# A change to a kernel

A Trainium2 kernel in raw Bass. Each change is traced through the code before it is run; then its result is given, and at the end why.

## The inputs

The reference program's inputs, by name, type and shape:

~~~text
x: float32 [2, 1024, 256]
ctx_1024: float32 [2, 64, 256]
mask_BxSxS2_bk1: bool [2, 1024, 64]
L0_attn_w_q: float32 [16, 256, 64]
L0_attn_w_k: float32 [16, 256, 64]
L0_attn_w_v: float32 [16, 256, 64]
L0_attn_w_o: float32 [1024, 256]
L0_xattn_W_kv: float32 [256, 512]
L0_xattn_b_kv: float32 [512]
L0_xattn_W_q: float32 [256, 256]
L0_xattn_b_q: float32 [256]
L0_xattn_W1: float32 [256, 1024]
L0_xattn_b1: float32 [1024]
L0_xattn_W2: float32 [1024, 256]
L0_xattn_b2: float32 [256]
L0_ffn_Wr: float32 [256, 8]
L0_ffn_br: float32 [8]
L0_ffn_W1: float32 [8, 256, 1024]
L0_ffn_b1: float32 [8, 1024]
L0_ffn_W2: float32 [8, 1024, 256]
L0_ffn_b2: float32 [8, 256]
L1_attn_W_qkv: float32 [256, 768]
L1_attn_b_qkv: float32 [768]
L1_attn_W_proj: float32 [256, 256]
L1_attn_b_proj: float32 [256]
L1_xattn_wq: float32 [256, 256]
L1_xattn_wk: float32 [256, 256]
L1_xattn_wv: float32 [256, 256]
L1_xattn_wo: float32 [256, 256]
L1_ffn_clip_x: float32 [1]
L1_ffn_clip_down: float32 [1]
L1_ffn_w_gate: float32 [704, 256]
L1_ffn_w_up: float32 [704, 256]
L1_ffn_w_down: float32 [256, 704]
~~~

## The kernel

This version passes the check below. Parts that the changes do not touch are left out, as marked.

~~~python
from contextlib import ExitStack
import concourse.bass as bass
from concourse import mybir
F32 = mybir.dt.float32
FR = mybir.dt.float32r
BF = mybir.dt.bfloat16
U8 = mybir.dt.uint8
I32 = mybir.dt.int32
ALU = mybir.AluOpType
ACT = mybir.ActivationFunctionType
AX = mybir.AxisListType
B, S, D, T = 2, 1024, 256, 2048
NT = T // 128
EPS = 1e-5
MAGIC = 12582912.0
# ... lines 16 to 24 stand in the diff
              "f_hpr f_sm f_par f_s1 f_res f_hp dve").split()
class Count:
    def __init__(self, sem):
        self.sem, self.n = sem, 0
    def up(self):
        self.n += 1
        return self.n
def pump(steps, n):
    for _ in range(n):
        while steps:
            try:
                next(steps[0])
                break
            except StopIteration:
                steps.pop(0)
class Work:
    def __init__(self):
        self.parts, self.left = [], 0
    def add(self, steps, n):
# ... lines 44 to 52 left out
def program(nc, A, out):
    ctx = ExitStack()
    with ctx:
        s = {n: ctx.enter_context(nc.semaphore(n)) for n in SEMAPHORES}
        def sb(c, name, shape, dt=F32):
            return c.enter_context(nc.sbuf_tensor(name, shape, dt))
        PS = ctx.enter_context(nc.psum_tensor("PS", [128, 8, 512], F32))
        def mm(e, o, l, r, start, stop, shared=False):
            return e.matmul(o, l, r, start=start, stop=stop, skip_group_check=shared)
        def mm3(e, o, l, r, first, last, shared=False):
            (lh, ll), (rh, rl) = l, r
            mm(e, o, lh, rh, first, False, shared)
            mm(e, o, ll, rh, False, False, shared)
            return mm(e, o, lh, rl, False, last, shared)
        kp = "(k p) n -> p k n"
        ident = sb(ctx, "ident", [128, 128])
        X = sb(ctx, "X", [128, NT, D])
        cols = sb(ctx, "cols", [128, A["cols"].shape[1]])
        st_s = sb(ctx, "st_s", [128, NT, 6])
        st_a = sb(ctx, "st_a", [128, NT, 2])
# ... lines 73 to 93 stand in the diff
        c.close()
        rows = sb(ctx, "rows", [128, 5, D])
        ones = sb(ctx, "ones", [128, 128])
        xh, xl = sb(ctx, "xh", [128, 2, T], FR), sb(ctx, "xl", [128, 2, T], FR)
# ... lines 98 to 101 left out
        V1 = sb(ctx, "s_V", [128, 8, 16, 32])
# ... lines 103 to 107 left out
        c_aT = sb(cm, "c_aT", [128, T])
        m_wr = sb(cm, "m_wr", [128, 2, 8])
        m_wrh, m_wrl = sb(cm, "m_wrh", [128, 2, 8], FR), sb(cm, "m_wrl", [128, 2, 8], FR)
        m_b2 = sb(cm, "m_b2", [8, D])
        m_L, m_D, m_G = (sb(cm, f"m_{x}", [128, NT, 8]) for x in ("L", "D", "G"))
        m_sc = sb(cm, "m_sc", [128, 8, NT])
        c = ExitStack()
        c_wq, c_wqh, c_wql = sb(c, "c_wq", [128, 2, D]), sb(c, "c_wqh", [128, 2, D], FR), sb(c, "c_wql", [128, 2, D], FR)
        c_wkv = sb(c, "c_wkv", [128, 2, 512])
# ... lines 117 to 124 stand in the diff
        R_M, N_F, LAG = 4, 8, 2
        m_g0 = [sb(c, f"m_g{i}", [128, 512]) for i in range(R_M)]
        m_gh = [sb(c, f"m_gh{i}", [128, 512], FR) for i in range(R_M)]
        m_gl = [sb(c, f"m_gl{i}", [128, 512], FR) for i in range(R_M)]
        gT = c_aT[0:8, :]
        c.close()
        cm.close()
        f_w = [sb(ctx, f"f_w{i}", [128, 6, D]) for i in range(2)]
        f_ws = sb(ctx, "f_ws", [128, 3, 14])
# ... lines 134 to 185 left out
        def norm_steps(e, own, tiles, waits):
# ... lines 187 to 234 left out
        R = [slice(0, 64), slice(64, 128)]
        ROW = [slice(64, 65), slice(0, 1)]
        N_G = 128
# ... lines 238 to 241 left out
        Y_B = ((7, 6, 3, 2), (2, 3, 4, 5))
# ... lines 243 to 245 left out
        def pe_l0(e):
            def turned(b):
                for i in range(4):
                    j0 = 8 * b + 2 * i
# ... lines 250 to 298 left out
            def totals(n, half, bk):
                e.wait_ge(s["a_add"], 14 * (n + 1))
                for a in range(2):
                    t = mm(e, PS[64 * a:64 * a + 64, bk, :], a_one[:, :],
                           a_sum[2 * (n % 2) + a][:, half * 512:half * 512 + 512], True, True)
                t.then_inc(s["a_dn"], 1)
            def first_pair(n, b):
# ... lines 306 to 329 stand in the diff
            first_pair(0, 0)
            for b in range(B):
                n0, m = 8 * b, 0
                for v in range(32):
                    q, j, js = v // 8, v % 8, slice((v % 8) * 128, (v % 8 + 1) * 128)
# ... lines 335 to 344 left out
                    t.then_inc(s["a_vp"], 1)
                    if m < 16 and (v >= 10 and v % 5 < 4 if b else v % 3 != 1):
                        natural(n0, m)
                        m += 1
# ... lines 349 to 355 stand in the diff
                    a, k = t // 8, t % 8
                    if x == 0:
                        e.wait_ge(s["a_ve"], 32 * (b + 1))
                        e.wait_ge(s["a_zero"], 12)
# ... lines 360 to 365 left out
                    ks, ms = slice(k * 128, (k + 1) * 128), list(maxima_at(t)) if nxt else []
# ... lines 367 to 393 left out
                for f in range(N_G * (b + 1) - 4, N_G * (b + 1) - 2):
                    weigh(f)
                weigh(N_G * (b + 1) - 2)
# ... lines 397 to 402 stand in the diff
                    totals(n0 + 7, half, half)
                if b == 0:
# ... lines 405 to 411 stand in the diff
                    e.wait_ge(s["t_tr"], 4 * b + i + 1)
                    e.activation(a_xh[:, :, i * 256:i * 256 + 256], PS[:, 4 + i % 2, :].rearrange("p (k n) -> p k n", k=2),
                                 ACT.Copy).then_inc(s["t_xh"], 1)
            def proj(n, u, bk):
                i, cs = n % 2, slice((u % 2) * 512, (u % 2) * 512 + 512)
                e.wait_ge(s["a_pj"], 4 * n + u + 1)
                for a in range(2):
                    if u < 2:
                        ins = e.activation(KH[i][a][R[a], cs], PS[R[a], bk, :], ACT.Copy)
                    else:
                        ins = e.activation(QS[i][a][R[a], cs], PS[R[a], bk, :], ACT.Copy, scale=0.125)
                ins.then_inc(s["a_qk"], 1)
            def query(n, a):
# ... lines 425 to 443 left out
            for b in range(B):
# ... lines 445 to 453 left out
                for x in range(N_G):
# ... lines 455 to 472 left out
                    if nxt and t in (8, 12):
                        query(n + 1, t // 12)
                    if nxt and t == 14:
                        max_rows(n + 1)
                emptied(16 * b + 15)
# ... lines 478 to 483 stand in the diff
                    h = a_xh[:, :, i * 256:i * 256 + 256]
                    e.wait_ge(s["t_xh"], 4 * b + i + 1)
                    e.tensor_tensor(a_xl[:, :, i * 256:i * 256 + 256], PS[:, 4 + i % 2, :].rearrange("p (k n) -> p k n", k=2),
                                    h.bitcast(F32), ALU.subtract).then_inc(s["t_xl"], 1)
            def low(n, u, bk):
                i, cs = n % 2, slice((u % 2) * 512, (u % 2) * 512 + 512)
                e.wait_ge(s["a_qk"], 4 * n + u + 1)
                for a in range(2):
                    if u < 2:
                        ins = e.tensor_tensor(KL[i][a][R[a], cs], PS[R[a], bk, :], KH[i][a][R[a], cs].bitcast(F32),
                                              ALU.subtract)
                    else:
                        ins = e.scalar_tensor_tensor(QS[i][a][R[1 - a], cs], PS[R[a], bk, :], 0.125,
# ... lines 497 to 509 left out
            def inverse(n, half, bk):
                for c in range(2):
                    r = PS[:, bk, c * 256:c * 256 + 256]
                    e.wait_ge(s["a_dn"], 2 * n + half + 1)
                    e.reciprocal(r, r).then_inc(own.sem, 1)
                    t = own.up()
                    yield
                z = a_Z[:, n % 8, half * 512:half * 512 + 512]
                e.wait_ge(own.sem, t)
# ... lines 519 to 532 stand in the diff
            e.wait_ge(s["a_wp"], 1)
            e.tensor_tensor(a_wl[:, :], a_wr[:, :], a_wh[:, :].bitcast(F32), ALU.subtract).then_inc(s["a_wp"], 1)
            turned(0)
            first_pair(0)
            for b in range(B):
                n0 = 8 * b
# ... lines 539 to 545 stand in the diff
                    for u in ((0, 1), (2,), (3,))[t] if nxt and t < 3 else ():
                        low(n + 1, u, U_B[u])
                    ms = list(maxima_at(t)) if nxt else []
                    for m in ms[:2]:
# ... lines 550 to 552 left out
                    if x >= 16 and t in (8, 9, 13, 14):
                        pump([quotient], 2 if t in (8, 13) else 1)
                    for m in ms[2:]:
                        maximum(n + 1, m)
# ... lines 557 to 565 stand in the diff
                    hi, lo = VW[q][:, 0:512], VW[q][:, 512:1024]
                    if q == 0:
                        e.wait_ge(s["a_vr"], 64 * (b + 1))
                    if b and q == 0:
                        e.wait_ge(s["a_s"], 2 * N_G)
                    e.tensor_copy(hi, a_wv[:, q, :]).then_inc(s["a_vw"], 1)
                    e.wait_ge(s["a_vw"], 2 * (4 * b + q) + 1)
                    e.tensor_tensor(lo, a_wv[:, q, :], hi.bitcast(F32), ALU.subtract).then_inc(s["a_vw"], 1)
# ... lines 574 to 609 left out
        def sp_l0(e):
            def tokens(g):
# ... lines 612 to 625 left out
            for n in range(16):
# ... lines 627 to 639 left out
                for a in range(2):
                    e.dma_start(QM[i][a][ROW[a], :].bitcast(F32),
                                a_mh[8 * a:8 * a + 8, i, :].bitcast(F32)).then_inc(s[f"row{i}"], 16)
                if n == 7:
                    e.wait_ge(s["a_pv"], N_G)
                    e.wait_ge(s["a_add"], 112)
# ... lines 646 to 651 stand in the diff
        last_of = {x: 8 * (1 + max(i for i, jb in enumerate(jobs) if jb[0] == x)) for x in range(-1, 8)}
# ... lines 653 to 665 left out
        for g in range(4):
# ... lines 667 to 669 left out
            at(n + 2, "gated bias", g, 1)
        for x in range(-1, 6):
            at(last_of[x] + LAG, "weights", x)
# ... lines 673 to 679 stand in the diff
                    who = "m_gT" if what[0] == "gates turned" else "m_b7"
                    count[who] += 1
                    b7_free[what] = before
                    before = b7[what] = (who, count[who])
# ... lines 684 to 752 stand in the diff
                    ex, g = jobs[jb]
                    W, cs, fs = Ws[(ex + 1) % 2], slice(g * 512, g * 512 + 512), slice(f * 128, f * 128 + 128)
                    if f == 0:
                        e.wait_ge(s["m_w2"], 2 * (ex + 2))
# ... lines 757 to 766 left out
                    t.then_inc(s["m_a"], 1)
                m = n - LAG
                if 0 <= m < N_SEQ:
                    jb, f = divmod(m, N_F)
# ... lines 771 to 776 stand in the diff
                        o = PS[:, 2 * (jb % 2) + q // 2, (q % 2) * 256:(q % 2) * 256 + 256]
                        l = slice(q * 128, q * 128 + 128)
# ... lines 779 to 784 stand in the diff
                    who, v = b7_free[what]
                    e.wait_ge(s[who], v)
                    if what[0] == "turn":
                        _, turn, g, half = what
# ... lines 789 to 806 left out
                    else:
                        _, g, half = what
                        who, v = b7["gates turned", g]
                        e.wait_ge(s[who], v)
                        e.wait_ge(s["c_l2"], 32)
                        for q in range(2):
                            j = 4 * g + 2 * half + q
                            t = mm(e, PS[:, 7, q * 256:(q + 1) * 256], gT[:, j * 128:(j + 1) * 128], m_b2[:, :], True, True)
# ... lines 815 to 845 stand in the diff
                    ex, r = jobs[jb][0], n % R_M
                    func, bcol = (ACT.Gelu, C_B1 + f) if ex < 0 else (ACT.Relu, C_MB1 + 8 * ex + f)
                    e.wait_ge(s["m_a"], n + 1)
                    if n >= R_M:
                        e.wait_ge(s["m_y"], n - R_M + 1)
                    e.activation(m_gh[r][:, :], PS[:, 4 + n % 3, :], func, bias=cols[:, bcol:bcol + 1]).then_inc(s["m_gh"], 1)
# ... lines 852 to 857 stand in the diff
                        e.wait_ge(s["m_p7"], b7_pe[what])
                        e.activation(xh[:, :, j * 128:(j + 2) * 128], PS[:, 7, :].rearrange("p (k n) -> p k n", k=2),
                                     ACT.Copy).then_inc(s["m_h7"], 1)
                    elif what[0] == "gates turned":
                        e.wait_ge(s["m_p7"], b7_pe[what])
# ... lines 863 to 865 left out
        def gate_steps(e, own, h):
            js = slice(8 * h, 8 * h + 8)
# ... lines 868 to 939 left out
            e.tensor_tensor(gt, dd, bc(GG), ALU.mult).then_inc(own.sem, 1)
            t = own.up()
            yield
            e.wait_ge(own.sem, t)
# ... lines 944 to 986 stand in the diff
                e.wait_ge(s["m_y"], 8 * jb + 8)
                for q in range(4):
                    j = 4 * g + q
                    ps = PS[:, 2 * (jb % 2) + q // 2, (q % 2) * 256:(q % 2) * 256 + 256]
                    if ex < 0:
                        e.wait_ge(s["c_xb"], j + 1)
                        e.tensor_tensor(X[:, j, :], ps, X[:, j, :], ALU.add).then_inc(s["m_fin"], 1)
# ... lines 994 to 1000 left out
            for n in range(max(plan) + 1):
# ... lines 1002 to 1004 left out
                    e.tensor_tensor(m_gl[r][:, :], m_g0[r][:, :], m_gh[r][:, :].bitcast(F32), ALU.subtract).then_inc(s["m_gl"], 1)
                m = n - LAG
                if 0 <= m < N_SEQ:
# ... lines 1008 to 1011 left out
                    if f == N_F - 1:
# ... lines 1013 to 1018 stand in the diff
                        slow.add(norm_steps(e, own, tiles, {j: xat[j] for j in tiles}), 25)
                    elif what[0] == "turn":
                        j = 4 * what[2] + 2 * what[3]
                        h = xh[:, :, j * 128:(j + 2) * 128]
                        e.wait_ge(s["m_h7"], turns[what])
# ... lines 1024 to 1041 left out
                for i in range(10 if slow.left else 7 if 0 in gated else 9):
                    if slow.left:
                        slow.step()
                    if gates.left and (i % 2 == 0 or not slow.left):
                        gates.step()
# ... lines 1047 to 1059 stand in the diff
                e.tensor_tensor(W["w1l"][:, :, :], raw1[:, :, :], W["w1h"][:, :, :].bitcast(F32),
                                ALU.subtract).then_inc(s["m_w1"], 1)
                e.wait_ge(s["m_r2"], 16 * (k + 1))
                e.tensor_copy(W["w2h"][:, :, :], raw2[:, :, :]).then_inc(s["m_w2"], 1)
                e.wait_ge(s["m_w2"], 2 * k + 1)
# ... lines 1065 to 1070 left out
                e.tensor_tensor(X[:, j, :], X[:, j, :], rows[:, 1, :], ALU.add).then_inc(s["c_xb"], 1)
            split(1)
            for n in sorted(plan):
                for what in plan[n]:
                    if what[0] == "weights":
                        split(what[1] + 3)
                    elif what[0] == "prepare":
                        e.wait_ge(s["m_y"], last_of[-1])
                        for i, (hi, lo) in enumerate(((s_vh, s_vl), (s_wh, s_wl))):
                            e.wait_ge(s["s_wrl"], 16 * (i + 1))
                            e.tensor_copy(hi[:, :], s_wr[:, :]).then_inc(s["s_w"], 1)
                            e.wait_ge(s["s_w"], 2 * i + 1)
# ... lines 1083 to 1095 stand in the diff
                    e.wait_ge(s["m_w1"], 2 * k)
                e.dma_start(raw1[:, :, :], w1.rearrange(kp, p=128)).then_inc(s["m_r1"], 16)
                if k:
                    e.wait_ge(s["m_w2"], 2 * k)
                e.dma_start(raw2[:, :, :], w2.rearrange(kp, p=128)).then_inc(s["m_r2"], 16)
# ... lines 1101 to 1146 left out
        count = {"s_b7": 0, "s_nr": 0, "t_xl": 16, "x_ql": 0}
        for what in order:
# ... lines 1149 to 1163 left out
        def turned(e, i, bk):
# ... lines 1165 to 1169 left out
        def project(e, j0, bk):
            for i in range(2):
                b, j = divmod(j0 + i, 8)
                for g in range(2):
                    t = mm(e, PS[:, bk, i * 256:i * 256 + 256], Zs[b][:, g, j * 128:(j + 1) * 128], s_wp[:, g, :], g == 0, g == 1)
            return t
        def query(e, g, m, bk):
            cs, ms = slice(g * 512, g * 512 + 512), slice(m * 128, m * 128 + 128)
# ... lines 1178 to 1513 left out
                    e.tensor_copy(s_wh[:, :], s_wr[:, :]).then_inc(s["s_w"], 1)
                    e.wait_ge(s["s_w"], 2 * g + 3)
                    e.tensor_tensor(s_wl[:, :], s_wr[:, :], s_wh[:, :].bitcast(F32), ALU.subtract).then_inc(s["s_w"], 1)
# ... lines 1517 to 2081 left out
    bq, bk = i["L1_attn_b_qkv"][0:256], i["L1_attn_b_qkv"][256:512]
# ... lines 2083 to 2124 left out
~~~

## The check

Each version is built for the chip and then run in the instruction-level simulator with its race detector on. The run must end, and the outputs must be finite and agree with the reference within bounds. A version can fail by a data race, a semaphore race, a deadlock, NaN or inf, wrong values, a read of memory that it has not written, or a refusal by the build. The simulator fills memory that was never written with NaN and refuses most reads of bytes that still belong to an earlier tile.

## Change 1, to the kernel above

~~~diff
--- before.py
+++ after.py
@@ -16,9 +16,9 @@
 IR = [128] * 5 + [64]
 C_BK, C_BQ, C_B1, C_MB1, C_LQ, C_LK = 0, 2, 4, 12, 76, 80
 SEMAPHORES = ("normed io0 io1 io2 io3 t_xl a_max t_tr a_wp a_pj a_low a_cp a_mhd a_nz a_n a_rw a_exp a_z a_pv a_add a_dn "
-              "a_wo a_ve a_yd a_y ident a_vw a_vp a_zero row0 row1 a_s t_xh a_qk a_wr a_vr cols c_l1 c_kv c_wqs c_qe c_q "
-              "c_kT c_sub c_s c_E c_e0 c_aT c_vd c_et c_ol c_o m_w2 m_g0 m_a m_gl m_fin m_y m_gate c_l2 m_p7 c_exp c_oh "
-              "m_gh m_h7 m_gT c_l0 rows c_xb m_b7 m_r1 m_w1 m_r2 s_wrl s_w s_z1 s_wpl s_g0 s_g1 s_g2 s_g3 s_n s_exp s_i "
+              "a_y a_wo a_ve a_yd c_kT c_qe c_vd ident a_vw a_vp a_zero row0 row1 a_s t_xh a_qk a_wr rows c_kv a_vr cols "
+              "c_l1 c_l0 c_l2 c_wqs c_q c_s c_sub c_exp c_E c_e0 c_et c_aT c_o c_oh c_ol m_fin m_w2 m_g0 m_a m_gl m_y "
+              "m_gate m_p7 m_gh m_h7 m_gT c_xb m_b7 m_r1 m_w1 m_r2 s_wrl s_w s_z1 s_wpl s_g0 s_g1 s_g2 s_g3 s_n s_exp s_i "
               "s_st s_b7 s_za s_pv s_red x_lk x_lv x_pl s_zm s_p7 s_ip x_qh s_hi s_zd0 s_zd1 s_mhd f_l0 f_l1 f_iv f_qv "
               "x_ql s_nr s_xb x_lq x_lh x_K0 x_K1 x_lm f_qp x_fp x_ev x_z x_lo x_zT x_o x_n0 x_n1 x_t x_min x_s x_q x_ft "
               "x_sub x_ex x_res f_max x_rcp x_mx f_dv f_sp f_xr f_xq f_xt f_h f_gu f_hq f_y f_yp f_cl f_e4 f_sil f_up f_hr "
@@ -73,21 +73,22 @@
         st_r = sb(ctx, "st_r", [128, 5, NT])
         c = ExitStack()
         a_V = sb(c, "a_V", [128, 8, 1024])
-        a_Z = sb(c, "a_Z", [128, 8, S])
         QS = [[sb(c, f"a_QS{i}{j}", [128, S], FR) for j in range(2)] for i in range(2)]
         KH = [[sb(c, f"a_KH{i}{j}", [128, S], FR) for j in range(2)] for i in range(2)]
         QM = [[sb(c, f"a_QM{i}{j}", [128, S], FR) for j in range(2)] for i in range(2)]
         KL = [[sb(c, f"a_KL{i}{j}", [128, S], FR) for j in range(2)] for i in range(2)]
+        a_sum = [sb(c, f"a_sum{i}", [128, S]) for i in range(4)]
+        a_one = sb(c, "a_one", [128, 64])
+        a_nm = sb(c, "a_nm", [128, 2, 16])
+        a_mh = sb(c, "a_mh", [16, 2, 128], FR)
+        sb(c, "a_gap", [128, 32])
+        a_Z = sb(c, "a_Z", [128, 8, S])
         N_P = 5
         a_P = sb(c, "a_P", [128, N_P, S])
         a_wo = a_P[:, 3:5, :].rearrange("p a (c n) -> p (a c) n", n=D)
         a_wv = a_P[:, 0:2, :].rearrange("p a (c n) -> p (a c) n", n=512)
-        a_sum = [sb(c, f"a_sum{i}", [128, S]) for i in range(4)]
         a_wr = sb(c, "a_wr", [128, 512])
         a_wh, a_wl = sb(c, "a_wh", [128, 512], FR), sb(c, "a_wl", [128, 512], FR)
-        a_one = sb(c, "a_one", [128, 64])
-        a_nm = sb(c, "a_nm", [128, 2, 16])
-        a_mh = sb(c, "a_mh", [16, 2, 128], FR)
         with ExitStack() as c1:
             a_xh, a_xl = sb(c1, "a_xh", [128, 2, S], FR), sb(c1, "a_xl", [128, 2, S], FR)
         a_wo1 = sb(c, "a_wo1", [128, 8, D])
@@ -117,8 +118,9 @@
         c_ct = sb(c, "c_ct", [128, 2, 128])
         c_kT = sb(c, "c_kT", [128, 2, 128])
         c_v = sb(c, "c_v", [128, D])
-        c_qT = sb(c, "c_qT", [128, 2, T])
         c_sm = sb(c, "c_sm", [128, 3, NT])
+        c_qT = [V1[:, 4:8, :, :].rearrange("p a h n -> p (a h n)").rearrange("p (k n) -> p k n", k=2),
+                sb(c, "c_qT1", [128, 2, S])]
         c_E = V1[:, 0:4, :, :].rearrange("p a h n -> p (a h n)").rearrange("p (j n) -> p j n", n=128)
         c.close()
         c = ExitStack()
@@ -306,24 +308,45 @@
                 e.wait_ge(s["a_z"], 32 * b)
                 for u, bk in enumerate(F_B):
                     proj(n, u, bk)
-            def project(b):
-                e.wait_ge(s["a_wo"], 16 * (b + 1))
-                if b == 0:
-                    e.wait_ge(s["a_ve"], 64)
-                else:
-                    e.wait_ge(s["a_exp"], 4 * N_G)
-                    e.wait_ge(s["a_z"], 64)
-                wo = (a_wo, a_wo1)[b]
-                for j0 in (0, 4):
-                    for ps in (range(7), (7,)):
-                        e.wait_ge(s["a_nz"], 16 * b + (14 if len(ps) > 1 else 15 + j0 // 4))
-                        for j in range(j0, j0 + 4):
-                            if j >= 4 and len(ps) > 1:
-                                e.wait_ge(s["a_yd"], 8 * b + j - 3)
-                            for p in ps:
-                                t = mm(e, PS[:, Y_B[b][j % 4], 0:256], a_Z[:, p, j * 128:(j + 1) * 128], wo[:, p, :], p == 0, p == 7)
-                            if p == 7:
-                                t.then_inc(s["a_y"], 1)
+            def out_tile(b, j, ps):
+                for p in ps:
+                    t = mm(e, PS[:, Y_B[b][j % 4], 0:256], a_Z[:, p, j * 128:(j + 1) * 128], (a_wo, a_wo1)[b][:, p, :],
+                           p == 0, p == 7)
+                if p == 7:
+                    t.then_inc(s["a_y"], 1)
+            def project_first():
+                e.wait_ge(s["a_wo"], 16)
+                e.wait_ge(s["a_ve"], 64)
+                e.wait_ge(s["a_nz"], 16)
+                for j in range(8):
+                    if j >= 4:
+                        e.wait_ge(s["a_yd"], j - 3)
+                    out_tile(0, j, range(8))
+            def project_last():
+                e.wait_ge(s["a_wo"], 32)
+                e.wait_ge(s["a_z"], 64)
+                e.wait_ge(s["t_xl"], 12)
+                e.wait_ge(s["a_nz"], 30)
+                for j in range(4):
+                    out_tile(1, j, range(7))
+                context_keys(e)
+                e.wait_ge(s["a_nz"], 31)
+                for j in range(4):
+                    out_tile(1, j, (7,))
+                e.wait_ge(s["a_nz"], 32)
+                for j in range(4, 8):
+                    e.wait_ge(s["a_yd"], 8 + j - 3)
+                    out_tile(1, j, range(8))
+                    if j == 4:
+                        for i, bk in enumerate((0, 1, 6, 0)):
+                            if i == 2:
+                                e.wait_ge(s["c_kT"], 1)
+                            if i == 3:
+                                e.wait_ge(s["c_qe"], 1)
+                            context_query(e, i // 2, i % 2, bk)
+                    if j == 5:
+                        e.wait_ge(s["c_vd"], 1)
+                        context_scores(e, 0, 7)
             e.wait_ge(s["ident"], 16)
             turned(0)
             e.wait_ge(s["t_xl"], 4)
@@ -349,7 +372,7 @@
                     if v == 25 + 5 * b:
                         rows_turned(n0)
                 if b:
-                    project(0)
+                    project_first()
                 for x in range(N_G):
                     g, n, t = N_G * b + x, n0 + x // 16, x % 16
                     nxt = n + 1 < n0 + 8
@@ -397,6 +420,12 @@
                 weigh(N_G * (b + 1) - 1)
                 if b == 0:
                     turned(1)
+                else:
+                    e.wait_ge(s["normed"], 8)
+                    for i in range(4):
+                        if i >= 2:
+                            e.wait_ge(s["t_xl"], 8 + i - 1)
+                        context_tokens(e, i, 4 + i % 2)
                 e.wait_ge(s["a_max"], N_G * (b + 1))
                 e.wait_ge(s["a_mhd"], n0 + 8)
                 for half in range(2):
@@ -405,7 +434,7 @@
                     e.wait_ge(s["t_xl"], 8)
                     e.wait_ge(s["a_nz"], 14)
                     first_pair(8, 1)
-            project(1)
+            project_last()
         def act_l0(e):
             def turned(b):
                 for i in range(4):
@@ -478,6 +507,8 @@
                 if b == 0:
                     turned(1)
                     first_pair(8)
+            for i in range(4):
+                context_tokens_high(e, i, 4 + i % 2)
         def dve_l0(e, own):
             def turned(b):
                 for i in range(4):
@@ -519,14 +550,12 @@
                 e.wait_ge(s["a_z"], 4 * n + 4)
                 e.tensor_tensor(z, z, PS[:, bk, :], ALU.mult).then_inc(s["a_nz"], 1)
                 yield
-            def project(b):
-                for jj in range(8 * b, 8 * b + 8):
-                    e.wait_ge(s["a_y"], jj + 1)
-                    e.scalar_tensor_tensor(X[:, jj, :], X[:, jj, :], 2.0, PS[:, Y_B[b][jj % 4], 0:256],
-                                           ALU.mult, ALU.add).then_inc(s["a_yd"], 1)
-                    if jj % 4 == 3:
-                        pump([norm_steps(e, own, list(range(jj - 3, jj + 1)),
-                                         {i: (s["a_yd"], i + 1) for i in range(jj - 3, jj + 1)})], 99)
+            def out_tile(b, jj):
+                e.wait_ge(s["a_y"], jj + 1)
+                e.scalar_tensor_tensor(X[:, jj, :], X[:, jj, :], 2.0, PS[:, Y_B[b][jj % 4], 0:256],
+                                       ALU.mult, ALU.add).then_inc(s["a_yd"], 1)
+            def norm(j0):
+                return norm_steps(e, own, list(range(j0, j0 + 4)), {i: (s["a_yd"], i + 1) for i in range(j0, j0 + 4)})
             e.memset(a_one[:, :], 1.0)
             e.wait_ge(s["a_wr"], 16)
             e.tensor_copy(a_wh[:, :], a_wr[:, :]).then_inc(s["a_wp"], 1)
@@ -539,7 +568,10 @@
                 for m in range(16):
                     maximum(n0, m)
                 if b:
-                    project(0)
+                    for j in range(8):
+                        out_tile(0, j)
+                        if j % 4 == 3:
+                            pump([norm(j - 3)], 99)
                 for x in range(N_G):
                     n, t = n0 + x // 16, x % 16
                     nxt = n + 1 < n0 + 8
@@ -557,9 +589,27 @@
                 if b == 0:
                     turned(1)
                     first_pair(8)
+                else:
+                    for i in range(4):
+                        context_tokens_low(e, i, 4 + i % 2)
                 for half in range(2):
                     pump([inverse(n0 + 7, half, half)], 3)
-            project(1)
+            e.wait_ge(s["rows"], 16)
+            e.wait_ge(s["c_kv"], 2)
+            e.tensor_tensor(c_v[:, :], PS[:, 7, 0:256], rows[:, 0, :], ALU.add).then_inc(s["c_vd"], 1)
+            for j in range(8, 12):
+                out_tile(1, j)
+            pump([norm(8)], 99)
+            softmax = context_softmax(e, own, 0, 7)
+            for j in range(12, 16):
+                out_tile(1, j)
+                if j in (13, 14):
+                    pump([softmax], 2 if j == 13 else 3)
+            slow = [norm(12)]
+            for g in range(2):
+                for m in range(2):
+                    pump(slow, 7)
+                    context_out_low(e, g, m, 2 + m)
         def pool_l0(e):
             def value_weights(b):
                 for q in range(4):
@@ -646,6 +696,14 @@
                     e.dma_start(a_wo[:, :, :], A["w_o"].rearrange("(c p) n -> p c n", p=128)).then_inc(s["a_wo"], 16)
             e.wait_ge(s["a_pj"], 64)
             e.dma_start(a_wo1[:, :, :], A["w_o"].rearrange("(c p) n -> p c n", p=128)).then_inc(s["a_wo"], 16)
+            e.wait_ge(s["a_pv"], 2 * N_G)
+            e.wait_ge(s["a_add"], 224)
+            e.dma_start(c_wkv[:, :, :], A["c_wkv"].rearrange(kp, p=128)).then_inc(s["c_l1"], 16)
+            e.dma_start(c_ct[:, :, :], A["ctxT"].rearrange(kp, p=128)).then_inc(s["c_l1"], 16)
+            e.dma_start(c_wq[:, :, :], A["c_wq"].rearrange(kp, p=128)).then_inc(s["c_l0"], 16)
+            e.dma_start(rows[:, :, :], A["rows"].partition_broadcast(128)).then_inc(s["rows"], 16)
+            e.dma_start(m_wr[:, :, :], A["m_wr"].rearrange(kp, p=128)).then_inc(s["c_l2"], 16)
+            e.dma_start(m_b2[:, :], A["m_b2"]).then_inc(s["c_l2"], 16)
         jobs = [(-1, g) for g in range(4)]
         jobs += [(x, g) for gg in ((0, 1), (2, 3)) for x in (0, 1) for g in gg]
         jobs += [(x, g) for x in range(2, 8) for g in range(4)]
@@ -673,7 +731,7 @@
         at(8 * 30, "prepare")
         N_SEQ = 8 * len(jobs)
         b7, b7_free, turns = {}, {}, {}
-        count, before = {"m_b7": 0, "m_gT": 0}, ("c_sub", 2)
+        count, before = {"m_b7": 0, "m_gT": 0}, ("c_ol", 8)
         for n in sorted(plan):
             for what in plan[n]:
                 if what[0] in ("turn", "logits", "gates turned", "gated bias"):
@@ -684,69 +742,138 @@
                     if what[0] == "turn":
                         turns[what] = len(turns) + 1
         b7_pe = {what: i + 1 for i, what in enumerate(b7)}
-        def pe_rest(e):
-            e.wait_ge(s["normed"], 16)
-            for i in range(8):
-                if i >= 2:
-                    e.wait_ge(s["t_xl"], 8 + i - 1)
-                for j in range(2):
-                    for k in range(2):
-                        t = e.transpose(PS[:, 6 + i % 2, k * 256 + j * 128:k * 256 + (j + 1) * 128],
-                                        X[:, 2 * i + j, k * 128:(k + 1) * 128], ident[:, :])
-                t.then_inc(s["t_tr"], 1)
+        EARLY = {0: [("tokens", 4, 7), ("tokens", 5, 2)], 1: [("tokens", 6, 3), ("tokens", 7, 7)],
+                 2: [("query", 2, 0, 2), ("query", 2, 1, 3)], 3: [("query", 3, 0, 7), ("query", 3, 1, 2)],
+                 5: [("scores", 1, 3)], 8: [("turned", 2, 7)], 9: [("out", 2, 0, 7)], 10: [("out", 2, 1, 7)],
+                 11: [("turned", 3, 0)], 12: [("out", 3, 0, 1), ("out", 3, 1, 7)]}
+        def context_tokens(e, i, bk):
+            e.wait_ge(s["normed"], 2 * i + 2)
+            for j in range(2):
+                for k in range(2):
+                    t = e.transpose(PS[:, bk, k * 256 + j * 128:k * 256 + (j + 1) * 128],
+                                    X[:, 2 * i + j, k * 128:(k + 1) * 128], ident[:, :])
+            t.then_inc(s["t_tr"], 1)
+        def context_tokens_high(e, i, bk):
+            e.wait_ge(s["t_tr"], 8 + i + 1)
+            e.activation(xh[:, :, i * 256:i * 256 + 256], PS[:, bk, :].rearrange("p (k n) -> p k n", k=2),
+                         ACT.Copy).then_inc(s["t_xh"], 1)
+        def context_tokens_low(e, i, bk):
+            h = xh[:, :, i * 256:i * 256 + 256]
+            e.wait_ge(s["t_xh"], 8 + i + 1)
+            e.tensor_tensor(xl[:, :, i * 256:i * 256 + 256], PS[:, bk, :].rearrange("p (k n) -> p k n", k=2),
+                            h.bitcast(F32), ALU.subtract).then_inc(s["t_xl"], 1)
+        def context_keys(e):
             e.wait_ge(s["c_l1"], 32)
             for m in range(2):
                 for k in range(2):
-                    t = mm(e, PS[:, 0, m * 128:(m + 1) * 128], c_wkv[:, k, m * 128:(m + 1) * 128], c_ct[:, k, :],
+                    t = mm(e, PS[:, 6, m * 128:(m + 1) * 128], c_wkv[:, k, m * 128:(m + 1) * 128], c_ct[:, k, :],
                            k == 0, k == 1)
             t.then_inc(s["c_kv"], 1)
             for b in range(B):
                 for k in range(2):
-                    t = mm(e, PS[64 * b:64 * b + 64, 1, 0:256], c_ct[:, k, b * 64:(b + 1) * 64], c_wkv[:, k, 256:512],
+                    t = mm(e, PS[64 * b:64 * b + 64, 7, 0:256], c_ct[:, k, b * 64:(b + 1) * 64], c_wkv[:, k, 256:512],
                            k == 0, k == 1)
             t.then_inc(s["c_kv"], 1)
+        def context_query(e, g, m, bk):
+            cs, ms = slice(g * 512, g * 512 + 512), slice(m * 128, m * 128 + 128)
             e.wait_ge(s["c_wqs"], 2)
-            for b in range(B):
-                for g in (2 * b, 2 * b + 1):
-                    e.wait_ge(s["t_xl"], 8 + 2 * g + 2)
-                    cs = slice(g * 512, g * 512 + 512)
-                    for m in range(2):
-                        i, ms = 2 * g + m, slice(m * 128, m * 128 + 128)
-                        if i >= 3:
-                            e.wait_ge(s["c_qe"], i - 2)
-                        for k in range(2):
-                            t = mm3(e, PS[:, 2 + i % 3, :], (c_wqh[:, k, ms], c_wql[:, k, ms]), (xh[:, k, cs], xl[:, k, cs]),
-                                    k == 0, k == 1)
-                        t.then_inc(s["c_q"], 1)
-                e.wait_ge(s["c_kT"], 1)
-                if b:
-                    e.wait_ge(s["c_sub"], 1)
-                for j in range(8):
-                    jj = 8 * b + j
-                    if j % 4 == 0:
-                        e.wait_ge(s["c_qe"], 2 * (jj // 4) + 2)
-                    for k in range(2):
-                        t = mm(e, PS[:, 5, j * 64:(j + 1) * 64], c_qT[:, k, jj * 128:(jj + 1) * 128],
-                               c_kT[:, k, b * 64:(b + 1) * 64], k == 0, k == 1)
-                t.then_inc(s["c_s"], 1)
-            for g in range(4):
-                e.wait_ge(s["c_E"], g // 2 + 1)
-                e.wait_ge(s["c_e0"], g // 2 + 1)
-                if g >= 2:
-                    e.wait_ge(s["c_aT"], g - 1)
+            e.wait_ge(s["t_xl"], 8 + 2 * g + 2)
+            for k in range(2):
+                t = mm3(e, PS[:, bk, :], (c_wqh[:, k, ms], c_wql[:, k, ms]), (xh[:, k, cs], xl[:, k, cs]), k == 0, k == 1)
+            t.then_inc(s["c_q"], 1)
+        def context_query_out(e, g, m, bk):
+            e.wait_ge(s["c_q"], 2 * g + m + 1)
+            e.activation(c_qT[g // 2][:, m, (g % 2) * 512:(g % 2) * 512 + 512], PS[:, bk, :], ACT.Identity,
+                         bias=cols[:, C_BQ + m:C_BQ + m + 1]).then_inc(s["c_qe"], 1)
+        def context_scores(e, b, bk):
+            e.wait_ge(s["c_qe"], 4 * b + 4)
+            for j in range(8):
+                for k in range(2):
+                    t = mm(e, PS[:, bk, j * 64:(j + 1) * 64], c_qT[b][:, k, j * 128:(j + 1) * 128],
+                           c_kT[:, k, b * 64:(b + 1) * 64], k == 0, k == 1)
+            t.then_inc(s["c_s"], 1)
+        def context_softmax(e, own, b, bk):
+            ps = PS[:, bk, :].rearrange("p (j n) -> p j n", j=8)
+            e8, js = c_E[:, 8 * b:8 * b + 8, 64 * b:64 * b + 64], slice(8 * b, 8 * b + 8)
+            mx, su, rc = (c_sm[:, i, js] for i in range(3))
+            e.wait_ge(s["c_s"], b + 1)
+            e.tensor_reduce(mx, ps, AX.X, ALU.max).then_inc(own.sem, 1)
+            t = own.up()
+            yield
+            e.wait_ge(own.sem, t)
+            e.tensor_tensor(e8, ps, mx.unsqueeze(2).to_broadcast([128, 8, 64]), ALU.subtract).then_inc(s["c_sub"], 1)
+            yield
+            e.wait_ge(s["c_exp"], b + 1)
+            e.tensor_reduce(su, e8, AX.X, ALU.add).then_inc(own.sem, 1)
+            t = own.up()
+            yield
+            e.wait_ge(own.sem, t)
+            e.reciprocal(rc, su).then_inc(own.sem, 1)
+            t = own.up()
+            yield
+            e.wait_ge(own.sem, t)
+            e.tensor_tensor(e8, e8, rc.unsqueeze(2).to_broadcast([128, 8, 64]), ALU.mult).then_inc(s["c_E"], 1)
+            yield
+        def context_exp(e, b):
+            e8 = c_E[:, 8 * b:8 * b + 8, 64 * b:64 * b + 64]
+            e.wait_ge(s["c_sub"], b + 1)
+            e.activation(e8, e8, ACT.Exp).then_inc(s["c_exp"], 1)
+        def context_turned(e, g, bk):
+            e.wait_ge(s["c_E"], g // 2 + 1)
+            e.wait_ge(s["c_e0"], g // 2 + 1)
+            for q in range(4):
+                t = e.transpose(PS[:, bk, q * 128:(q + 1) * 128], c_E[:, 4 * g + q, :], ident[:, :])
+            t.then_inc(s["c_et"], 1)
+        def context_turned_out(e, g, bk):
+            e.wait_ge(s["c_et"], g + 1)
+            e.activation(c_aT[:, g * 512:(g + 1) * 512], PS[:, bk, :], ACT.Copy).then_inc(s["c_aT"], 1)
+        def context_out(e, g, m, bk):
+            e.wait_ge(s["c_aT"], g + 1)
+            mm(e, PS[:, bk, :], c_v[:, m * 128:(m + 1) * 128], c_aT[:, g * 512:(g + 1) * 512], True, True).then_inc(s["c_o"], 1)
+        def context_out_high(e, g, m, bk):
+            e.wait_ge(s["c_o"], 2 * g + m + 1)
+            e.activation(xh[:, m, g * 512:(g + 1) * 512], PS[:, bk, :], ACT.Copy).then_inc(s["c_oh"], 1)
+        def context_out_low(e, g, m, bk):
+            cs = slice(g * 512, g * 512 + 512)
+            e.wait_ge(s["c_oh"], 2 * g + m + 1)
+            e.tensor_tensor(xl[:, m, cs], PS[:, bk, :], xh[:, m, cs].bitcast(F32), ALU.subtract).then_inc(s["c_ol"], 1)
+        def pe_rest(e):
+            for g in range(2):
+                context_turned(e, g, g)
+            for g in range(2):
+                for m in range(2):
+                    if g:
+                        e.wait_ge(s["c_ol"], m + 1)
+                    else:
+                        e.wait_ge(s["a_yd"], 13 + m)
+                    context_out(e, g, m, 2 + m)
+            e.wait_ge(s["a_yd"], 16)
+            def early(what):
+                if what[0] == "tokens":
+                    _, i, bk = what
+                    if i in (5, 6):
+                        e.wait_ge(s["c_ol"], i - 2)
+                    if i == 7:
+                        e.wait_ge(s["t_xl"], 13)
+                    context_tokens(e, i, bk)
+                elif what[0] == "query":
+                    _, g, m, bk = what
+                    if (g, m) == (2, 1):
+                        e.wait_ge(s["t_xl"], 15)
+                    if (g, m) == (3, 1):
+                        e.wait_ge(s["c_qe"], 5)
+                    context_query(e, g, m, bk)
+                elif what[0] == "scores":
+                    context_scores(e, what[1], what[2])
+                elif what[0] == "turned":
+                    if what[1] == 3:
+                        e.wait_ge(s["m_fin"], 4)
+                    context_turned(e, what[1], what[2])
                 else:
-                    e.wait_ge(s["c_vd"], 1)
-                for q in range(4):
-                    t = e.transpose(PS[:, g % 2, q * 128:(q + 1) * 128], c_E[:, 4 * g + q, :], ident[:, :])
-                t.then_inc(s["c_et"], 1)
-                e.wait_ge(s["c_aT"], g + 1)
-                for m in range(2):
-                    if g == 0:
-                        e.wait_ge(s["c_qe"], 8)
-                    else:
-                        e.wait_ge(s["c_ol"], 2 * g + m - 1)
-                    mm(e, PS[:, 2 + m, :], c_v[:, m * 128:(m + 1) * 128], c_aT[:, g * 512:(g + 1) * 512],
-                       True, True).then_inc(s["c_o"], 1)
+                    _, g, m, bk = what
+                    if m:
+                        e.wait_ge(s["c_ol"], (0, 0, 5, 6)[g])
+                    context_out(e, g, m, bk)
             for n in range(max(plan) + 1):
                 if n < N_SEQ:
                     jb, f = divmod(n, N_F)
@@ -771,6 +898,8 @@
                     ex, r = jobs[jb][0], m % R_M
                     W = Ws[(ex + 1) % 2]
                     e.wait_ge(s["m_gl"], m + 1)
+                    if m == 16:
+                        e.wait_ge(s["c_ol"], 7)
                     for q in range(4):
                         if f == 0 and jb >= 2 and q % 2 == 0:
                             e.wait_ge(s["m_fin"], 4 * (jb - 2) + q + 2)
@@ -779,6 +908,8 @@
                         t = mm3(e, o, (m_gh[r][:, l], m_gl[r][:, l]), (W["w2h"][:, f, :], W["w2l"][:, f, :]),
                                 f == 0 and q % 2 == 0, f == N_F - 1, shared=True)
                     t.then_inc(s["m_y"], 1)
+                for what in EARLY.get(n, []):
+                    early(what)
                 for what in plan.get(n, []):
                     if what not in b7:
                         continue
@@ -815,31 +946,28 @@
                     t.then_inc(s["m_p7"], 1)
         def act_rest(e):
             e.wait_ge(s["cols"], 16)
-            for i in range(8):
-                e.wait_ge(s["t_tr"], 8 + i + 1)
-                e.activation(xh[:, :, i * 256:i * 256 + 256], PS[:, 6 + i % 2, :].rearrange("p (k n) -> p k n", k=2),
-                             ACT.Copy).then_inc(s["t_xh"], 1)
             e.wait_ge(s["c_kv"], 1)
             for m in range(2):
-                ins = e.activation(c_kT[:, m, :], PS[:, 0, m * 128:(m + 1) * 128], ACT.Identity,
+                ins = e.activation(c_kT[:, m, :], PS[:, 6, m * 128:(m + 1) * 128], ACT.Identity,
                                    bias=cols[:, C_BK + m:C_BK + m + 1])
             ins.then_inc(s["c_kT"], 1)
-            for b in range(B):
-                for i in range(4 * b, 4 * b + 4):
-                    g, m = divmod(i, 2)
-                    e.wait_ge(s["c_q"], i + 1)
-                    e.activation(c_qT[:, m, g * 512:(g + 1) * 512], PS[:, 2 + i % 3, :], ACT.Identity,
-                                 bias=cols[:, C_BQ + m:C_BQ + m + 1]).then_inc(s["c_qe"], 1)
-                e8 = c_E[:, 8 * b:8 * b + 8, 64 * b:64 * b + 64]
-                e.wait_ge(s["c_sub"], b + 1)
-                e.activation(e8, e8, ACT.Exp).then_inc(s["c_exp"], 1)
-            for g in range(4):
-                cs = slice(g * 512, (g + 1) * 512)
-                e.wait_ge(s["c_et"], g + 1)
-                e.activation(c_aT[:, cs], PS[:, g % 2, :], ACT.Copy).then_inc(s["c_aT"], 1)
+            for i, bk in enumerate((0, 1, 6, 0)):
+                context_query_out(e, i // 2, i % 2, bk)
+            context_exp(e, 0)
+            for g in range(2):
+                context_turned_out(e, g, g)
+            for g in range(2):
                 for m in range(2):
-                    e.wait_ge(s["c_o"], 2 * g + m + 1)
-                    e.activation(xh[:, m, cs], PS[:, 2 + m, :], ACT.Copy).then_inc(s["c_oh"], 1)
+                    context_out_high(e, g, m, 2 + m)
+            def early(what):
+                if what[0] == "tokens":
+                    context_tokens_high(e, what[1], what[2])
+                elif what[0] == "query":
+                    context_query_out(e, what[1], what[2], what[3])
+                elif what[0] == "turned":
+                    context_turned_out(e, what[1], what[2])
+                elif what[0] == "out":
+                    context_out_high(e, what[1], what[2], what[3])
             for n in range(max(plan) + 1):
                 if n < N_SEQ:
                     jb, f = divmod(n, N_F)
@@ -852,6 +980,10 @@
                     if n >= R_M:
                         e.wait_ge(s["m_gl"], n - R_M + 1)
                     e.activation(m_g0[r][:, :], PS[:, 4 + n % 3, :], func, bias=cols[:, bcol:bcol + 1]).then_inc(s["m_g0"], 1)
+                for what in EARLY.get(n, []):
+                    early(what)
+                if n == 6:
+                    context_exp(e, 1)
                 for what in plan.get(n, []):
                     if what[0] == "turn":
                         j = 4 * what[2] + 2 * what[3]
@@ -944,43 +1076,15 @@
             e.scalar_tensor_tensor(gt, gt, 1e-9, gt, ALU.is_gt, ALU.mult).then_inc(s["m_gate"], 1)
             yield
         def dve_rest(e, own):
-            e.wait_ge(s["normed"], 16)
             e.memset(ones[:, :], 1.0)
-            for i in range(8):
-                h = xh[:, :, i * 256:i * 256 + 256]
-                e.wait_ge(s["t_xh"], 8 + i + 1)
-                e.tensor_tensor(xl[:, :, i * 256:i * 256 + 256], PS[:, 6 + i % 2, :].rearrange("p (k n) -> p k n", k=2),
-                                h.bitcast(F32), ALU.subtract).then_inc(s["t_xl"], 1)
-            e.wait_ge(s["c_l0"], 16)
-            e.tensor_copy(c_wqh[:, :, :], c_wq[:, :, :]).then_inc(s["c_wqs"], 1)
-            e.wait_ge(s["c_wqs"], 1)
-            e.tensor_tensor(c_wql[:, :, :], c_wq[:, :, :], c_wqh[:, :, :].bitcast(F32), ALU.subtract).then_inc(s["c_wqs"], 1)
-            e.wait_ge(s["c_l2"], 32)
-            e.tensor_copy(m_wrh[:, :, :], m_wr[:, :, :]).then_inc(s["c_wqs"], 1)
-            e.wait_ge(s["c_wqs"], 3)
-            e.tensor_tensor(m_wrl[:, :, :], m_wr[:, :, :], m_wrh[:, :, :].bitcast(F32), ALU.subtract).then_inc(s["c_wqs"], 1)
-            e.wait_ge(s["rows"], 16)
-            e.wait_ge(s["c_kv"], 2)
-            e.tensor_tensor(c_v[:, :], PS[:, 1, 0:256], rows[:, 0, :], ALU.add).then_inc(s["c_vd"], 1)
-            for b in range(B):
-                ps = PS[:, 5, :].rearrange("p (j n) -> p j n", j=8)
-                e8, js = c_E[:, 8 * b:8 * b + 8, 64 * b:64 * b + 64], slice(8 * b, 8 * b + 8)
-                mx, su, rc = (c_sm[:, i, js] for i in range(3))
-                e.wait_ge(s["c_s"], b + 1)
-                e.tensor_reduce(mx, ps, AX.X, ALU.max).then_inc(own.sem, 1)
-                e.wait_ge(own.sem, own.up())
-                e.tensor_tensor(e8, ps, mx.unsqueeze(2).to_broadcast([128, 8, 64]), ALU.subtract).then_inc(s["c_sub"], 1)
-                e.wait_ge(s["c_exp"], b + 1)
-                e.tensor_reduce(su, e8, AX.X, ALU.add).then_inc(own.sem, 1)
-                e.wait_ge(own.sem, own.up())
-                e.reciprocal(rc, su).then_inc(own.sem, 1)
-                e.wait_ge(own.sem, own.up())
-                e.tensor_tensor(e8, e8, rc.unsqueeze(2).to_broadcast([128, 8, 64]), ALU.mult).then_inc(s["c_E"], 1)
-            for g in range(4):
-                for m in range(2):
-                    cs = slice(g * 512, g * 512 + 512)
-                    e.wait_ge(s["c_oh"], 2 * g + m + 1)
-                    e.tensor_tensor(xl[:, m, cs], PS[:, 2 + m, :], xh[:, m, cs].bitcast(F32), ALU.subtract).then_inc(s["c_ol"], 1)
+            softmax = context_softmax(e, own, 1, 3)
+            def early(what):
+                if what[0] == "tokens":
+                    context_tokens_low(e, what[1], what[2])
+                elif what[0] == "scores":
+                    pump([softmax], 2)
+                elif what[0] == "out":
+                    context_out_low(e, what[1], what[2], what[3])
             slow, gates, gated, held, xat = Work(), Work(), set(), [], {}
             def finish(jb):
                 ex, g = jobs[jb]
@@ -1013,6 +1117,10 @@
                         held.append(jb)
                 while held and (jobs[held[0]][0] < 0 or jobs[held[0]][1] // 2 in gated):
                     finish(held.pop(0))
+                for what in EARLY.get(n, []):
+                    early(what)
+                if n == 7:
+                    pump([softmax], 3)
                 for what in plan.get(n, []):
                     if what[0] == "norm":
                         tiles = range(4 * what[2], 4 * what[2] + 4)
@@ -1047,13 +1155,24 @@
                         if gates.left % N_GATE == 0:
                             gated.add(len(gated))
         def pool_rest(e):
-            e.wait_ge(s["normed"], 16)
+            e.wait_ge(s["c_l0"], 16)
+            e.tensor_copy(c_wqh[:, :, :], c_wq[:, :, :]).then_inc(s["c_wqs"], 1)
+            e.wait_ge(s["c_wqs"], 1)
+            e.tensor_tensor(c_wql[:, :, :], c_wq[:, :, :], c_wqh[:, :, :].bitcast(F32), ALU.subtract).then_inc(s["c_wqs"], 1)
+            e.wait_ge(s["c_l2"], 32)
+            e.tensor_copy(m_wrh[:, :, :], m_wr[:, :, :]).then_inc(s["c_wqs"], 1)
+            e.wait_ge(s["c_wqs"], 3)
+            e.tensor_tensor(m_wrl[:, :, :], m_wr[:, :, :], m_wrh[:, :, :].bitcast(F32), ALU.subtract).then_inc(s["c_wqs"], 1)
             for b in range(B):
                 e.memset(c_E[:, 8 * b:8 * b + 8, 64 * (1 - b):64 * (2 - b)], 0.0).then_inc(s["c_e0"], 1)
             def split(k):
                 W = Ws[k % 2]
                 if k >= 2:
                     e.wait_ge(s["m_y"], last_of[k - 3])
+                elif k:
+                    e.wait_ge(s["a_y"], 16)
+                else:
+                    e.wait_ge(s["a_dn"], 32)
                 e.wait_ge(s["m_r1"], 16 * (k + 1))
                 e.tensor_copy(W["w1h"][:, :, :], raw1[:, :, :]).then_inc(s["m_w1"], 1)
                 e.wait_ge(s["m_w1"], 2 * k + 1)
@@ -1083,13 +1202,6 @@
                             e.tensor_tensor(lo[:, :], s_wr[:, :], hi[:, :].bitcast(F32), ALU.subtract).then_inc(s["s_w"], 1)
                         e.memset(V1[:, :, :, 16:32], 1.0).then_inc(s["s_z1"], 1)
         def sp_rest(e):
-            e.wait_ge(s["normed"], 16)
-            e.dma_start(rows[:, :, :], A["rows"].partition_broadcast(128)).then_inc(s["rows"], 16)
-            e.dma_start(c_wq[:, :, :], A["c_wq"].rearrange(kp, p=128)).then_inc(s["c_l0"], 16)
-            e.dma_start(c_wkv[:, :, :], A["c_wkv"].rearrange(kp, p=128)).then_inc(s["c_l1"], 16)
-            e.dma_start(c_ct[:, :, :], A["ctxT"].rearrange(kp, p=128)).then_inc(s["c_l1"], 16)
-            e.dma_start(m_wr[:, :, :], A["m_wr"].rearrange(kp, p=128)).then_inc(s["c_l2"], 16)
-            e.dma_start(m_b2[:, :], A["m_b2"]).then_inc(s["c_l2"], 16)
             def load(k):
                 w1, w2 = (A["m_w1"][k - 1], A["m_w2"][k - 1]) if k else (A["c_w1"], A["c_w2"])
                 if k:
~~~

### Trace

1. Hunks in order.
 - `SEMAPHORES`: names reordered.
 - Layer-0 buffers: `a_Z` moves behind `a_mh`; `a_sum`, `a_one`, `a_nm`, `a_mh` move forward; a 128-byte `a_gap` is added.
 - `c_qT`: becomes a pair, half in `V1[:, 4:8]` and half in `c_qT1`.
 - PE `project` becomes `project_first` and `project_last`, with context keys, queries and scores on banks 6, 7, 0, 1.
 - PE loop end: `context_tokens` 0..3 on banks 4 and 5. ACT and DVE get the matching high and low steps.
 - DVE: `out_tile`, `norm`, `softmax` and `context_out_low` interleaved.
 - SP: the context loads are issued after `a_pv` 256 and `a_add` 224.
 - `before` becomes `("c_ol", 8)`.
 - `EARLY` puts the second context half inside MLP trips n = 0..12 on PE, ACT and DVE.
 - Pool: takes over the `c_wqs` splits and adds waits in `split`. The old `normed` 16 waits go.

2. Semaphore names. `c_kT c_qe c_vd rows c_kv c_l0 c_l2 c_exp c_oh` all reappear once, and none is dropped from the printed list. This closes.

3. Moved buffers, offsets from the start of `a_V`: `a_V` 0-32768, QS/KH/QM/KL 32768-98304, `a_sum` 98304-114688, `a_one`/`a_nm`/`a_mh`/gap to 116224, `a_Z` 116224-148992. Later, `rows` takes 0-5120, `ones` to 5632, `xh` to 22016 and `xl` to 38400. Are these written while layer 0 still reads? `rows` follows `a_pv` 256. `xh` follows `t_tr` 9, which PE posts after the last `weigh`. `xl` over QS follows that chain too. These close. Where `V1` and the c_ tensors lie against `a_Z` depends on left-out lines 98-101 and 103-107, so nothing is claimed.

4. Token banks. `t_tr`, `t_xh` and `t_xl` start at 8. `context_tokens(e, i, 4 + i % 2)` waits `t_xl` 9 and 10 for i = 2, 3. `project_last` waits `t_xl` 12 before tiles 2 and 3 use banks 4 and 5. Is the removed `a_exp` 512 wait missed? `weigh` consumes the exp results before PE gets there, but its body is left out.

5. Keys and queries. Keys go to bank 6 and values to bank 7, after `a_z` 64 and `a_nz` 30. Queries use banks 0, 1, 6, 0: `a_nz` 32 frees 0 and 1, `c_kT` 1 frees 6, `c_qe` 1 frees 0 again. Scores on bank 7 wait `c_vd` 1 and `c_qe` 4. Ordered.

6. Could DVE and PE lock? DVE posts `c_vd` after both inverses, then tiles 8..11. PE tile 12 needs `a_yd` 9 and tile 13 needs `a_yd` 10, and scores follow tile 13. DVE pumps softmax after `out_tile(1, 13)`: 2 steps (max, subtract). After tile 14 it pumps 3 (sum, reciprocal, multiply), the sum waiting `c_exp` 1, which ACT posts after four query outputs. No cycle. The norm gets 4×7 = 28 pumps against the 25 that `slow.add(..., 25)` names.

7. `EARLY` banks.
 - Tokens 4 on bank 7, after softmax 0 (`c_E` 1).
 - Tokens 5 and 6 on banks 2 and 3, after `c_ol` 3 and 4.
 - Tokens 7 on bank 7, after `t_xl` 13.
 - Query (2,0) on bank 2 at `t_xl` 14; (2,1) on bank 3 at 15; (3,0) on bank 7 at 16; (3,1) on bank 2 at `c_qe` 5.
 - Scores 1 on bank 3 at `c_qe` 8.
 - Turned 2 on bank 7 at `c_E` 2.
 - Turned 3 on bank 0 at `m_fin` 4.
 - Job 2 at m = 16 waits `c_ol` 7.

 Bank use is ordered.

8. SBUF under these trips. Between `c_wq` and `m_g0` the code has `c.close()` and `c = ExitStack()`, so `m_g0`, `m_gh`, `m_gl` are allocated from the address where `c_wq` began. Offsets from there:
 - `c_wq` 0-2048, `c_wqh` 2048-4096, `c_wql` 4096-6144, `c_wkv` 6144-10240, `c_ct` to 11264, `c_kT` 11264-12288, `c_v` 12288-13312, `c_sm` to 13504, `c_qT1` 13504-21696.
 - `m_g0[0..3]` 0-8192, `m_gh[0..3]` 8192-16384, `m_gl` 16384-24576.

 So `m_g0[1]` is `c_wqh`, `m_g0[2]` covers `c_wql`, `m_gh[1]` (10240-12288) covers `c_kT`, `m_gh[2]` covers `c_v`, and `m_gl[0]` lies in `c_qT1`. Previously all context work came before trip 0; that order is gone.

9. Trip n = 0: ACT writes `m_gh[0]` (8192-10240, `c_wkv`) and `m_g0[0]` (`c_wq`). Both are dead: `c_kv` was waited, and `c_wqs` 2 came before the queries. Harmless.

10. Trip n = 1: ACT writes `m_gh[1]` and `m_g0[1]` after `m_a` 2. The conditions `if n >= R_M` add no wait, since n = 1. Trip n = 2 on PE: `context_query(e, 2, 0, 2)` reads `c_wqh[:, k, ms]`. Does something order them? PE waits `c_wqs` 2 (old), `t_xl` 14 (tokens 5, handled by ACT and DVE in trip 0) and, for m = 0, `m_gl` 1 (trip 0). None comes from ACT's trip-1 writes. In the other direction ACT's write waits only `m_a` 2, posted by PE before the query is issued. Neither side is ordered.

11. Continuing: query (2,1) waits `t_xl` 15, which goes through ACT's tokens 6 in trip 1, after its `m_g0[1]` write. That read is ordered but sees GELU values in place of weights. Scores 1 at n = 5 read `c_kT` after `m_gh[1]` destroyed its bytes, and `context_out` at n = 9 reads `c_v` after `m_gh[2]`. No later reload of these tensors is printed.

12. Could another line keep the areas apart? The close, the new stack and the four `R_M`/`m_g` lines are consecutive, and no allocation stands between them. The first close/reopen already shows reuse by design.

13. Weighing. Bank ordering and counts close. The overlay of `m_g0`/`m_gh`/`m_gl` on live `c_wqh`, `c_kT`, `c_v`, `c_qT1` is fixed by the allocation order. The earliest meeting is ACT's trip-1 write of `m_g0[1]` against PE's query (2,0), which nothing orders. The forecast is a data race.

Verdict before the run: it fails with a data race (chance of passing: 12 in 100).

### Result

The version failed with a data race.

~~~text
RaceCondition: Single-core race (core 0)
READ(c_wqh) without proper synchronization with prior op WRITE(m_g1) which is Activation instruction #848, but this READ is only synchronized with Activation instructions through #846.
Prior Instruction I-17504 : ACT Activation out=[dt.float32@m_g1_set:[[512, 128], [1, 512]]] in=[dt.float32@PS_set+2560:[[4096, 128], [1, 512]], dt.float32@cols_set+5:[[84, 128], [1, 1]], 1, 0] func=ActivationFunctionType.Gelu  update:S[m_g0]++1
Current Instruction I-4611 :  PE Matmult wait:S[t_xl]>=14 out=[dt.float32@PS_set+1024:[[4096, 128], [1, 512]]] in=[dt.float32r@xh_set+1024:[[4096, 128], [1, 512]], dt.float32r@c_wqh_set:[[512, 128], [1, 128]]] start_tensor_calc=True stop_tensor_calc=False tile_size=(128, 128) tile_position=(0, 0) 
~~~

## Trying a fix

Steps 8 and 10 found this fault: `WRITE(m_g1)`, Activation #848, is trip 1's GELU store, and `READ(c_wqh)`, I-4611 waiting `t_xl` 14, is query (2,0), synchronized with Activation only through #846. Step 11's `c_kT` and `c_v`, and `c_qT1` and `c_wql`, need the same separation.

~~~diff
--- before.py
+++ after.py
@@ -114,12 +114,8 @@
         m_sc = sb(cm, "m_sc", [128, 8, NT])
         c = ExitStack()
-        c_wq, c_wqh, c_wql = sb(c, "c_wq", [128, 2, D]), sb(c, "c_wqh", [128, 2, D], FR), sb(c, "c_wql", [128, 2, D], FR)
+        c_wq = sb(c, "c_wq", [128, 2, D])
         c_wkv = sb(c, "c_wkv", [128, 2, 512])
         c_ct = sb(c, "c_ct", [128, 2, 128])
-        c_kT = sb(c, "c_kT", [128, 2, 128])
-        c_v = sb(c, "c_v", [128, D])
-        c_sm = sb(c, "c_sm", [128, 3, NT])
-        c_qT = [V1[:, 4:8, :, :].rearrange("p a h n -> p (a h n)").rearrange("p (k n) -> p k n", k=2),
-                sb(c, "c_qT1", [128, 2, S])]
+        c_qT = [V1[:, 4:8, :, :].rearrange("p a h n -> p (a h n)").rearrange("p (k n) -> p k n", k=2)] * 2
         c_E = V1[:, 0:4, :, :].rearrange("p a h n -> p (a h n)").rearrange("p (j n) -> p j n", n=128)
         c.close()
@@ -129,4 +125,8 @@
         m_gh = [sb(c, f"m_gh{i}", [128, 512], FR) for i in range(R_M)]
         m_gl = [sb(c, f"m_gl{i}", [128, 512], FR) for i in range(R_M)]
+        c_wqh, c_wql = sb(c, "c_wqh", [128, 2, D], FR), sb(c, "c_wql", [128, 2, D], FR)
+        c_kT = sb(c, "c_kT", [128, 2, 128])
+        c_v = sb(c, "c_v", [128, D])
+        c_sm = sb(c, "c_sm", [128, 3, NT])
         gT = c_aT[0:8, :]
         c.close()
~~~

The live context tensors now lie behind the twelve `m_g` buffers; only the spent `c_wq`, `c_wkv` and `c_ct` share their bytes. Both query halves use `V1[:, 4:8]`: scores 0 precede the second half's writes through `c_s`, `c_sub`. The area peaks at 30912 bytes, 1024 above the original 29888, likely within the limit. Left-out allocations, the new layer-0 overlays and faults hidden behind the first race are the remaining risks, so a pass is somewhat likelier than not. Chance of passing: 62 in 100.

The patched version passed the check.

The run confirms that moving the live context tensors off the `m_g` bytes clears the race, and no second fault showed; nothing was run on a chip. This cures the fault and keeps `EARLY`. It gives up a separate `c_qT1`: both halves use one `V1` range, in an order that `c_s` and `c_sub` already gave. The limit, called "likely", held. No run tested the `V1` move or any single tensor's move alone. The printed code shows no further place to mend; where `V1` and the moved tensors lie against the layer-0 buffers rests on left-out lines and on the check.

## Why change 1 failed

The deciding rule comes from the code's allocation order: a tensor allocated after a stack closes can take the closed tensors' bytes, so a write to shared bytes must be ordered after the last use of the old contents. Before the change, program order on PE and the `m_a` waits protected these lines, because the context queries ran before trip 0. A chip would be harmed too: engines synchronize only through semaphores (the Trainium skill, "Trainium Architecture — The Big Picture"), and a query that does follow the write would read GELU output as weights.

The trace in hindsight. The forecast was right. Steps 8 and 10 decided it: the overlay in bytes, and the pair that no wait orders in either direction. Step 9 holds: `m_g0[0]` and `m_gh[0]` cover only `c_wq` and part of `c_wkv`, which are dead by trip 0. Step 3 left `V1` and `a_Z` open, and step 4 leaned on the left-out `weigh` body; the patched version keeps both areas and the check reported nothing there. The reads of overwritten bytes in step 11 could not show before the race stopped the run; the patched version removes their overlays.

To carry over. When work is moved later into a loop, compare the byte ranges of every tensor it reads or writes with those of tensors allocated after a stack close, and find what orders each reuse after the last use of the old contents.
